# A change to a kernel

A Trainium2 kernel in raw Bass. Each change is traced through the code before it is run; then its result is given, and at the end why.

## The inputs

The reference program's inputs, by name, type and shape:

~~~text
x: float32 [32, 112, 256]
ctx_1024: float32 [32, 375, 256]
L0_attn_norm_w: float32 [256]
L0_attn_norm_b: float32 [256]
L0_attn_qkv_w: float32 [768, 256]
L0_attn_qkv_b: float32 [768]
L0_attn_proj_w: float32 [256, 256]
L0_attn_proj_b: float32 [256]
L0_xattn_w_cq: float32 [256]
L0_xattn_b_cq: float32 []
L0_xattn_w_c: float32 [256]
L0_xattn_b_c: float32 []
L0_xattn_w_q: float32 [256]
L0_xattn_b_q: float32 []
L0_xattn_W_l: float32 [256, 1024]
L0_xattn_b_l: float32 [256]
L0_ffn_gate_w: float32 [8, 256]
L0_ffn_correction_bias: float32 [8]
L0_ffn_Wg: float32 [8, 256, 128]
L0_ffn_Wu: float32 [8, 256, 128]
L0_ffn_Wd: float32 [8, 128, 256]
L0_ffn_Wg_s: float32 [256, 128]
L0_ffn_Wu_s: float32 [256, 128]
L0_ffn_Wd_s: float32 [128, 256]
~~~

## The kernel

This version passes the check below. Parts that the changes do not touch are left out, as marked.

~~~python
from contextlib import ExitStack
import numpy as np
import concourse.bass as bass
from concourse import mybir
F32 = mybir.dt.float32
F32R = mybir.dt.float32r
ALU = mybir.AluOpType
ACT = mybir.ActivationFunctionType
AX = mybir.AxisListType.X
P = 128
STREAMS = 4
LN_EPS = 1e-5
# ... lines 13 to 19 left out
def f32(ap):
    return ap.bitcast(F32)
def decoder_layer(nc, x, ctx, ctx_t, norm_w, norm_b, qkv_wt, qk_b, v_b, proj_wt, proj_b, w_cq, b_cq, w_c, b_c,
                  w_q, b_q, wl_t, b_l, gate_t, corr, wg, wu, wd, wg_s, wu_s, wd_s, ident_in, tri8_in,
                  tri4_in, diag_in, out):
    B, L, D = x.shape
    S = ctx.shape[1]
    KB = D // P
    I = wg.shape[2]
    G = STREAMS
    NGRP = B // G
    SB = 125
    NSB = S // SB
    SP_ = S + S % 2
    TOK = G * L
    PAIRS = G // 2
    ATT_SCALE = float(1.0 / np.sqrt(L))
# ... lines 37 to 47 left out
    with outer:
        bank = [outer.enter_context(nc.psum_tensor(f"bank{n}", [P, 512], F32)) for n in range(8)]
# ... lines 50 to 52 left out
        with ExitStack() as c1:
            def sb(name, shape, dt=F32):
                return c1.enter_context(nc.sbuf_tensor(name, shape, dt))
            def sem(name):
                return c1.enter_context(nc.semaphore(name))
            v_bank = bank[4:6]
            z_bank = bank[4:6]
# ... lines 60 to 73 stand in the diff
            pb_wide, bl_wide, wc_wide = sb("pb_wide", [L, D]), sb("bl_wide", [L, D]), sb("wc_wide", [L, D])
            wcq, wq = sb("wcq", [P, KB]), sb("wq", [P, KB])
            b3, b_sum = sb("b3", [L, 3]), sb("b_sum", [L, 1])
            diag = sb("diag", [L, G, G])
# ... lines 78 to 83 left out
            h_hi, h_lo = sb("h_hi", [P, KB, TOK], F32R), sb("h_lo", [P, KB, TOK], F32R)
            v_hi, v_lo = sb("v_hi", [P, KB, TOK], F32R), sb("v_lo", [P, KB, TOK], F32R)
            op_hi = [sb(f"op_hi{j}", [P, 512], F32R) for j in range(G)]
            op_lo = [sb(f"op_lo{j}", [P, 512], F32R) for j in range(G)]
            tmp = [tmp_all[:, j, :] for j in range(G)]
            smx, ssum, sinv = sb("smx", [P, G, 2]), sb("ssum", [P, G, 2]), sb("sinv", [P, G, 2])
            x1 = sb("x1", [L, G, D])
            st2, mv2, r2a, r2 = sb("st2", [L, G, 6]), sb("mv2", [L, G, 2]), sb("r2a", [L, G]), sb("r2", [L, G])
# ... lines 92 to 97 stand in the diff
            ctxtf = sb("ctxtf", [P, G, KB, S])
            ctx_hi, ctx_lo = sb("ctx_hi", [SB, G, NSB, D], F32R), sb("ctx_lo", [SB, G, NSB, D], F32R)
            ctxt_hi, ctxt_lo = sb("ctxt_hi", [P, G, KB, SP_], F32R), sb("ctxt_lo", [P, G, KB, SP_], F32R)
            smx2, ssum2, sinv2 = sb("smx2", [L, G]), sb("ssum2", [L, G]), sb("sinv2", [L, G])
# ... lines 102 to 104 left out
            b4 = sb("b4", [L, G])
            bm = sb("bm", [L, G, G])
# ... lines 107 to 116 stand in the diff
            t_h, h_hi_ok, h_lo_ok = sem("h_transposed"), sem("h_hi_ready"), sem("h_lo_ready")
            qk_mm, qk_f_ok, qk_hi_ok, qk_lo_ok = sem("qk_product"), sem("qk_biased"), sem("qk_hi_ready"), sem("qk_lo_ready")
            v_mm, v_hi_ok, v_lo_ok = sem("v_product"), sem("v_hi_ready"), sem("v_lo_ready")
            sc_mm, smx_ok, exp_ok, sinv_ok = sem("scores_product"), sem("scores_max"), sem("scores_exp"), sem("scores_inv_sum")
            w_hi_ok, w_lo_ok = sem("probs_hi_ready"), sem("probs_lo_ready")
            g_mm, g_hi_ok, g_lo_ok = sem("probs_proj_product"), sem("probs_proj_hi"), sem("probs_proj_lo")
            ao_mm, x1_ok, st2_ok, mv2_ok = sem("attention_out"), sem("x1_ready"), sem("ln2_stats"), sem("ln2_moments")
            r2a_ok, r2_ok, c_ok, x1b_ok = sem("ln2_var_eps"), sem("ln2_rstd"), sem("c_ready"), sem("x1_biased")
            rdot_ok = sem("row_term_ready")
            t_c, ct_ok, c_hi_ok, c_lo_ok = sem("c_transposed"), sem("ct_ready"), sem("c_hi_ready"), sem("c_lo_ready")
            ctw_ok, cw_hi_ok, cw_lo_ok = sem("c_weighted"), sem("cw_hi_ready"), sem("cw_lo_ready")
            cx_hi_ok, cx_lo_ok = sem("context_hi_ready"), sem("context_lo_ready")
            s_mm, smx2_ok, exp2_ok, sinv2_ok = sem("similarity"), sem("sim_max"), sem("sim_exp"), sem("sim_inv_sum")
# ... lines 130 to 132 left out
            t_x, x_hi_ok, x_lo_ok = sem("x23_transposed"), sem("x23_hi_ready"), sem("x23_lo_ready")
            t_m, mneg_ok, mexp_ok, minv_ok, mrow_ok = sem("m_transposed"), sem("m_max"), sem("m_exp"), sem("m_inv_sum"), sem("b_att_rows")
# ... lines 135 to 142 stand in the diff
            block = c1.enter_context(nc.Block())
            @block.sync
            def _(sp):
                sp.dma_start(xt[:, :, :], x_tiles[:, 0:G, :]).then_inc(x_in, 16)
                sp.dma_start(ident[:, :], ident_in).then_inc(w_in, 16)
                sp.dma_start(nw[:, :], norm_w).then_inc(w_in, 16)
                sp.dma_start(nb[:, :], norm_b).then_inc(w_in, 16)
# ... lines 150 to 168 stand in the diff
                        sp.wait_ge(hh_ok, G * (i + 1))
                        sp.wait_ge(res0_ok, G * (i + 1))
                        sp.wait_ge(w_in, 16)
                        sp.dma_start(xt[:, :, :], x_tiles[:, bass.ds(batch + G, G), :]).then_inc(x_in, 16)
                        for j in range(G):
                            sp.wait_ge(cx_lo_ok, G * i + j + 1)
                            sp.wait_ge(w_in, 16)
                            load_context(batch + G, j)
# ... lines 177 to 185 stand in the diff
                group(NGRP - 1, True)
                sp.wait_ge(x2_st, 16 * (NGRP + 1))
            @block.tensor
            def _(pe):
                pe.wait_ge(wide, 1)
                for k in range(KB):
                    pe.matmul(m_bank[0:L, :], nb_wide[:, k, :], wqkv_f[:, k, 0:2 * D], start=(k == 0), stop=(k == KB - 1))
                for half in range(KB):
                    for k in range(KB):
                        last = pe.matmul(v_bank[0][:, half:half + 1], wqkv_f[:, k, 2 * D + half * P:2 * D + (half + 1) * P],
# ... lines 196 to 202 stand in the diff
                        for k in range(KB):
                            t = pe.transpose(bank[j][:, k * L:(k + 1) * L], hh[:, j, k * P:(k + 1) * P], ident[0:L, 0:L])
# ... lines 205 to 207 left out
                def group(i, last_group):
                    ev = [G * i + j + 1 for j in range(G)]
                    for j in range(G):
                        pe.wait_ge(h_lo_ok, ev[j])
                        for k in range(KB):
                            t = slice(j * L, (j + 1) * L)
                            last = mm3(pe, bank[j][0:L, :], h_hi[:, k, t], h_lo[:, k, t], wqkv_hi[:, k, 0:2 * D],
                                       wqkv_lo[:, k, 0:2 * D], k == 0, k == KB - 1)
                        last.then_inc(qk_mm, 1)
                    def scores(j):
                        pe.wait_ge(qk_lo_ok, ev[j])
                        for half in range(KB):
                            q = slice(half * P, (half + 1) * P)
                            last = mm3(pe, bank[j][:, half * D:(half + 1) * D], op_hi[j][0:L, q], op_lo[j][0:L, q],
                                       op_hi[j][0:L, D:2 * D], op_lo[j][0:L, D:2 * D], True, True)
                        last.then_inc(sc_mm, 1)
                    def v_product(half):
                        n = slice(2 * D + half * P, 2 * D + (half + 1) * P)
                        for k in range(KB):
                            last = mm3(pe, v_bank[half][:, 0:TOK], wqkv_hi[:, k, n], wqkv_lo[:, k, n], h_hi[:, k, :], h_lo[:, k, :],
                                       k == 0, k == KB - 1)
                        last.then_inc(v_mm, 1)
                    scores(0)
                    pe.wait_ge(x2_ok, PAIRS * (i + 1))
                    v_product(0)
                    scores(1)
# ... lines 234 to 240 stand in the diff
                                n = slice(q * D + half * P, q * D + (half + 1) * P)
# ... lines 242 to 249 stand in the diff
                            n = slice(k * D, (k + 1) * D)
# ... lines 251 to 269 stand in the diff
                        for k in range(KB):
# ... lines 271 to 278 stand in the diff
                            last = pe.transpose(bank[j][0:SB, b * L:(b + 1) * L], tmp[j][0:L, b * SB:(b + 1) * SB], ident[0:L, 0:L])
                        last.then_inc(t_a, 1)
                    pe.wait_ge(m4_ok, G * (i + 1))
                    pe.transpose(m_bank[0:G, 0:L], m4[:, :], ident[0:L, 0:L]).then_inc(t_m, 1)
                    for j in range(G):
                        pe.wait_ge(a_lo_ok, ev[j])
                        for b in range(NSB):
                            t = slice(b * L, (b + 1) * L)
                            last = mm3(pe, bank[j][0:L, 0:D], op_hi[j][0:SB, t], op_lo[j][0:SB, t], ctx_hi[:, j, b, :],
                                       ctx_lo[:, j, b, :], b == 0, b == NSB - 1)
                        last.then_inc(c2q_mm, 1)
                    for j in range(2):
# ... lines 291 to 296 left out
                        if j == 0:
                            pe.transpose(m_bank[0:L, P:P + G], mrow[:, :], ident[0:G, 0:G]).then_inc(t_b, 1)
# ... lines 299 to 307 left out
                    for j in range(G):
# ... lines 309 to 311 left out
                        for k in range(2 * KB):
# ... lines 313 to 315 left out
                            if j == 0 and k == 0:
                                for h in range(KB):
                                    last = pe.transpose(m_bank[:, h * G:(h + 1) * G], q2c_row[:, h * P:(h + 1) * P], ident[0:G, 0:G])
# ... lines 319 to 322 left out
                    for j in range(G):
                        for k in range(KB):
                            last = mm3(pe, z_of(j), x4_hi[:, j, k, :], x4_lo[:, j, k, :], wl_hi[:, 3 * KB + k, :],
                                       wl_lo[:, 3 * KB + k, :], False, k == KB - 1, skip_group_check=True)
                        if j % 2:
                            last.then_inc(z_mm, 1)
                turn_h(0)
                with pe.Fori(0, NGRP - 1) as i:
                    group(i, False)
                group(NGRP - 1, True)
            @block.scalar
            def _(act):
                def residual(g):
                    act.wait_ge(x_in, 16 * (g + 1))
# ... lines 337 to 339 left out
                    for j in range(G):
                        act.activation(res[:, j, :], xt[:, j, :], ACT.Identity, bias=ln1[:, 9, j:j + 1],
                                       scale=ln1[:, 7, j:j + 1]).then_inc(res0_ok, 1)
                def context_hi(i, j):
                    act.wait_ge(cx_in[j], 32 * (i + 1))
                    act.activation(ctxt_hi[:, j, :, 0:S], ctxtf[:, j, :, :], ACT.Copy)
                    act.activation(ctx_hi[:, j, :, :], ctxf[0:SB, j, :, :], ACT.Copy).then_inc(cx_hi_ok, 1)
                def h_high(g):
                    for j in range(G):
                        act.wait_ge(t_h, G * g + j + 1)
                        act.activation(h_hi[:, :, j * L:(j + 1) * L], bank[j][:, 0:KB * L].rearrange("p (k t) -> p k t", k=KB),
                                       ACT.Copy).then_inc(h_hi_ok, 1)
                def group(i, last):
                    ev = [G * i + j + 1 for j in range(G)]
                    def qk_high(j):
                        act.wait_ge(qk_f_ok, ev[j])
                        act.activation(op_hi[j][0:L, :], tmp[j][0:L, :], ACT.Copy).then_inc(qk_hi_ok, 1)
                    def exps(j):
# ... lines 358 to 364 stand in the diff
                        act.wait_ge(sinv_ok, ev[j])
                        for half in range(KB):
# ... lines 367 to 372 stand in the diff
                    qk_high(2)
                    qk_high(3)
                    exps(0)
                    probs_high(0)
                    exps(1)
# ... lines 378 to 400 stand in the diff
                                       accum_out=ssum2[:, j:j + 1]).then_inc(exp2_ok, 1)
                    for j in range(G):
                        act.wait_ge(t_a, ev[j])
                        act.activation(op_hi[j][0:SB, 0:NSB * L], bank[j][0:SB, 0:NSB * L], ACT.Copy).then_inc(a_hi_ok, 1)
                    act.wait_ge(mneg_ok, i + 1)
                    act.activation(mexp[:, :], m_bank[0:G, 0:L], ACT.Exp, bias=mneg[:, :], accum_out=msum[:, :]).then_inc(mexp_ok, 1)
                    for j in range(G):
                        act.wait_ge(c2q_mm, ev[j])
                        act.wait_ge(sinv2_ok, ev[j])
                        act.activation(tmp[j][0:L, 0:D], bank[j][0:L, 0:D], ACT.Copy, scale=sinv2[:, j:j + 1]).then_inc(c2q_ok, 1)
                    for j in range(G):
                        act.wait_ge(t_x, ev[j])
                        act.activation(op_hi[j][:, 0:2 * KB * L], bank[j][:, 0:2 * KB * L], ACT.Copy).then_inc(x_hi_ok, 1)
# ... lines 414 to 416 left out
                    act.activation(x4_hi[:, :, :, :], x4[:, :, :, :], ACT.Copy).then_inc(x4_hi_ok, 1)
                    if not last:
                        h_high(i + 1)
                        context_hi(i + 1, 1)
# ... lines 421 to 428 stand in the diff
                    group(i, False)
                group(NGRP - 1, True)
            @block.gpsimd
            def _(pool):
# ... lines 433 to 455 left out
                def residual_bias(g):
                    for j in range(G):
                        pool.wait_ge(res0_ok, G * g + j + 1)
                        pool.tensor_tensor(res[:, j, :], res[:, j, :], pb_wide[:, :], ALU.add).then_inc(res_ok, 1)
                def context_lo(i, j):
                    pool.wait_ge(cx_hi_ok, G * i + j + 1)
                    pool.tensor_tensor(ctxt_lo[:, j, :, 0:S], ctxtf[:, j, :, :], f32(ctxt_hi[:, j, :, 0:S]), ALU.subtract)
                    pool.tensor_tensor(ctx_lo[:, j, :, :], ctxf[0:SB, j, :, :], f32(ctx_hi[:, j, :, :]), ALU.subtract).then_inc(cx_lo_ok, 1)
                def group(i, last):
                    ev = [G * i + j + 1 for j in range(G)]
                    for j in range(G):
                        pool.wait_ge(qk_hi_ok, ev[j])
                        pool.tensor_tensor(op_lo[j][0:L, :], tmp[j][0:L, :], f32(op_hi[j][0:L, :]), ALU.subtract).then_inc(qk_lo_ok, 1)
# ... lines 469 to 485 stand in the diff
                    if not last:
# ... lines 487 to 495 stand in the diff
                    group(i, False)
                group(NGRP - 1, True)
            @block.vector
            def _(dve):
                def ln1_moments(g):
                    dve.wait_ge(x_in, 16 * (g + 1))
# ... lines 502 to 509 left out
                def normalise_h(g):
# ... lines 511 to 513 left out
                    for j in range(G):
                        dve.tensor_scalar(hh[:, j, :], xt[:, j, :], mv1[:, j, 0:1], ln1[:, 6, j:j + 1], ALU.subtract,
                                          ALU.mult).then_inc(hh_ok, 1)
                def h_low(g):
                    for j in range(G):
                        dve.wait_ge(h_hi_ok, G * g + j + 1)
                        t = slice(j * L, (j + 1) * L)
                        dve.tensor_tensor(h_lo[:, :, t], bank[j][:, 0:KB * L].rearrange("p (k t) -> p k t", k=KB),
                                          f32(h_hi[:, :, t]), ALU.subtract).then_inc(h_lo_ok, 1)
                def group(i, last):
# ... lines 524 to 532 stand in the diff
                    def probs_low(j):
                        dve.wait_ge(w_hi_ok, ev[j])
                        for half in range(KB):
                            n = slice(half * D, (half + 1) * D)
                            w = dve.scalar_tensor_tensor(op_lo[j][:, n], tmp[j][:, n], sinv[:, j, half:half + 1], f32(op_hi[j][:, n]),
                                                         ALU.mult, ALU.subtract)
                        w.then_inc(w_lo_ok, 1)
                    def x1_sum(j):
                        dve.wait_ge(ao_mm, ev[j])
                        dve.tensor_tensor(x1[:, j, :], bank[j][0:L, 0:D], res[:, j, :], ALU.add).then_inc(x1_ok, 1)
                    def x1_stats(j):
                        dve.wait_ge(x1_ok, ev[j])
                        dve.bn_stats(st2[:, j, :], x1[:, j, :]).then_inc(st2_ok, 1)
                    def x1_moments(j):
                        dve.wait_ge(st2_ok, ev[j])
                        dve.tensor_copy(held[0:L, 1 + j:2 + j], mhalf[:, 0:1])
                        dve.bn_aggr(mv2[:, j, :], st2[:, j, :]).then_inc(mv2_ok, 1)
                    def c_rows(j):
# ... lines 551 to 556 stand in the diff
                    score_max(0)
# ... lines 558 to 562 left out
                    score_max(3)
# ... lines 564 to 614 stand in the diff
                        dve.reciprocal(sinv2[:, j:j + 1], ssum2[:, j:j + 1]).then_inc(sinv2_ok, 1)
                    for j in range(G):
                        if j == 1:
                            dve.wait_ge(t_m, i + 1)
                            dve.reduce_max(mneg[:, :], m_bank[0:G, 0:L], AX, negate=True).then_inc(mneg_ok, 1)
                        dve.wait_ge(a_hi_ok, ev[j])
                        dve.tensor_tensor(op_lo[j][0:SB, 0:NSB * L], bank[j][0:SB, 0:NSB * L], f32(op_hi[j][0:SB, 0:NSB * L]),
                                          ALU.subtract).then_inc(a_lo_ok, 1)
# ... lines 623 to 625 left out
                    dve.tensor_scalar(mrow[:, :], mexp[:, :], minv[:, 0:1], None, ALU.mult).then_inc(mrow_ok, 1)
                    for j in range(G):
                        dve.wait_ge(c2q_ok, ev[j])
                        dve.tensor_tensor(tmp[j][0:L, D:2 * D], tmp[j][0:L, 0:D], c[:, j, :], ALU.mult).then_inc(x3_ok, 1)
                        if j == 0 and not last:
                            ln1_moments(i + 1)
                        if j == 1:
                            dve.wait_ge(t_b, i + 1)
                            dve.tensor_copy(b4[:, :], m_bank[0:L, P:P + G]).then_inc(b4_ok, 1)
                            dve.wait_ge(b4_ok, i + 1)
                            dve.tensor_tensor(bm[:, :, :], diag[:, :, :], b4[:, :].unsqueeze(2).to_broadcast([L, G, G]),
                                              ALU.mult).then_inc(bm_ok, 1)
                    for j in range(G):
                        dve.wait_ge(x_hi_ok, ev[j])
                        dve.tensor_tensor(op_lo[j][:, 0:2 * KB * L], bank[j][:, 0:2 * KB * L], f32(op_hi[j][:, 0:2 * KB * L]),
                                          ALU.subtract).then_inc(x_lo_ok, 1)
                        if j == 1:
                            dve.wait_ge(q2c_mm, i + 1)
                            dve.tensor_copy(q2c_row[:, :], m_bank[0:G, D:2 * D]).then_inc(q2cr_ok, 1)
                    dve.wait_ge(t_q, i + 1)
                    dve.tensor_copy(q2c[:, :, :], m_bank[:, 0:KB * G].rearrange("p (k g) -> p k g", k=KB)).then_inc(q2c_ok, 1)
# ... lines 647 to 653 left out
                    dve.tensor_tensor(x4_lo[:, :, :, :], x4[:, :, :, :], f32(x4_hi[:, :, :, :]), ALU.subtract).then_inc(x4_lo_ok, 1)
# ... lines 655 to 657 left out
                    for q in range(PAIRS):
                        dve.wait_ge(z_mm, PAIRS * i + q + 1)
                        dve.tensor_tensor(x1[:, 2 * q:2 * q + 2, :], z_bank[q][0:L, :].rearrange("p (g d) -> p g d", g=2),
                                          x1[:, 2 * q:2 * q + 2, :], ALU.add).then_inc(x2_ok, 1)
# ... lines 662 to 669 left out
                dve.memset(f32(ctxt_hi[:, :, :, S:SP_]), 0.0).then_inc(consts, 1)
# ... lines 671 to 696 stand in the diff
        with ExitStack() as c2:
            def sb(name, shape, dt=F32):
                return c2.enter_context(nc.sbuf_tensor(name, shape, dt))
            def sem(name):
                return c2.enter_context(nc.semaphore(name))
            T = FFN_TILES
            g_bank, u_bank, y_bank, h_bank = bank[0:2], bank[2:4], bank[4:6], bank[6:8]
# ... lines 704 to 750 left out
            def _(sp):
# ... lines 752 to 755 left out
                def spread_cw(g, p):
# ... lines 757 to 759 left out
                    sp.dma_start(cw_wide[p][:, :, :], cw_dram[p].partition_broadcast(P)).then_inc(cw_in, 16)
# ... lines 761 to 765 left out
                sp.dma_start(corr_w[:, :], corr.partition_broadcast(P)).then_inc(wk_in, 16)
                sp.dma_start(tri8[:, :, :], tri8_in.partition_broadcast(P)).then_inc(wk_in, 16)
                sp.dma_start(tri4[:, :, :], tri4_in.partition_broadcast(P)).then_inc(wk_in, 16)
                sp.dma_start(gate_f[:, :, :], gate_t.rearrange("(k p) n -> p k n", p=P)).then_inc(wk_in, 16)
                for e in ORDER:
                    for half, (w, ws) in enumerate(((wg, wg_s), (wu, wu_s))):
                        src = ws if e == NEXP else w[e]
                        sp.dma_start(wgu_f[:, e, half, :, :], src.rearrange("(k p) n -> p k n", p=P)).then_inc(wx_in[e], 16)
# ... lines 774 to 877 left out
            def _(act):
                def h3_high(g, p):
                    for k in range(KB):
                        act.wait_ge(t_h3, KB * g + k + 1)
                        act.activation(h3_hi[p][:, k, :], h_bank[k][:, :], ACT.Copy).then_inc(h3_hi_ok, 1)
                def copy_logits(g):
                    act.wait_ge(lg_mm, g + 1)
                    act.activation(lgt[:, :], h_bank[0][0:2 * NEXP, :], ACT.Copy).then_inc(lgt_ok, 1)
                def exp_logits(g):
                    act.wait_ge(lg_ok, g + 1)
                    act.activation(den[:, :, :], lg[:, :, :], ACT.Exp, scale=-1.0).then_inc(eneg_ok, 1)
                def copy_cw(g):
# ... lines 890 to 892 left out
                    act.activation(cwt[:, :], h_bank[0][0:NEXP, :], ACT.Copy).then_inc(cwt_ok, 1)
                def split_high(n):
# ... lines 895 to 897 left out
                    act.activation(wd_hi[:, e, :], wd_f[:, e, :], ACT.Copy).then_inc(w_hi_ok, 1)
# ... lines 899 to 902 left out
                def act_high(g, p, n):
                    act.wait_ge(af_ok, NE * g + n + 1)
                    act.activation(a_hi[n % (AHEAD + 1)][:, :], af[(p + n) % 2][:, :], ACT.Copy).then_inc(a_hi_ok, 1)
# ... lines 906 to 937 left out
            def _(pool):
                def rstd(g):
# ... lines 940 to 942 left out
                    pool.tensor_tensor(r3a[:, :], mv3[:, :, 1], eps2[:, :], ALU.add).then_inc(r3a_ok, 1)
                    pool.wait_ge(r3a_ok, g + 1)
                    pool.tensor_tensor(r3[:, :], r3a[:, :], mhalf2[:, :], ALU.pow).then_inc(r3_ok, 1)
                def expert(g, p, n):
# ... lines 947 to 950 left out
                    pool.tensor_tensor(sg[b][:, :], sg[b][:, :], cw_wide[p][:, ORDER[n], :], ALU.mult).then_inc(sgw_ok, 1)
# ... lines 952 to 963 left out
            def _(dve):
# ... lines 965 to 974 left out
                def normalise(g):
# ... lines 976 to 979 left out
                    for t in range(T):
                        dve.tensor_scalar(h3[:, t, :], x2n[:, t, :], mv3[:, t, 0:1], r3[:, t:t + 1], ALU.subtract,
                                          ALU.mult).then_inc(h3_ok, 1)
                def h3_low(g, p):
                    for k in range(KB):
                        dve.wait_ge(h3_hi_ok, KB * g + k + 1)
                        dve.tensor_tensor(h3_lo[p][:, k, :], h_bank[k][:, :], f32(h3_hi[p][:, k, :]), ALU.subtract).then_inc(h3_lo_ok, 1)
                def sum_logits(g):
# ... lines 988 to 990 left out
                    dve.tensor_tensor(lg[:, :, :], lg2[:, :, 0:NEXP], lg2[:, :, NEXP:2 * NEXP], ALU.add).then_inc(lg_ok, 1)
# ... lines 992 to 1034 left out
                def product(g, p, n):
# ... lines 1036 to 1041 left out
                    dve.tensor_tensor(af[b][:, :], u_bank[b][:, :], sg[b][:, :], ALU.mult).then_inc(af_ok, 1)
# ... lines 1043 to 1100 left out
def kernel(**inputs):
# ... lines 1102 to 1104 left out
    D = a["x"].shape[2]
# ... lines 1106 to 1127 left out
~~~

## The check

Each version is built for the chip and then run in the instruction-level simulator with its race detector on. The run must end, and the outputs must be finite and agree with the reference within bounds. A version can fail by a data race, a semaphore race, a deadlock, NaN or inf, wrong values, a read of memory that it has not written, or a refusal by the build. The simulator fills memory that was never written with NaN and refuses most reads of bytes that still belong to an earlier tile. The race detector takes semaphore waits and drains, with what follows from them, as order. Queue order serves between TensorE's matmuls and transposes, except in the row-tile case below; on another engine it does not order a compute instruction's write after an earlier compute instruction's read, whatever the distance. It also counts as data races, when nothing orders them, two engines on one PSUM bank and 32-partition quadrant, reads included; two matmuls from different row tiles of one tiling mode into one bank and quadrant; and two Pool instructions in which different Q7 cores both read or both write the same 16 partitions, the cores being counted from each operand's start partition. A wait on an engine's compute instruction covers its earlier compute instructions. Most reads of SBUF or PSUM bytes last written under another tensor's name are refused, padding included.

## Change 1, to the kernel above

~~~diff
--- before.py
+++ after.py
@@ -60,14 +60,13 @@
             m_bank = bank[6]
             ctxf = sb("ctxf", [P, G, NSB, D])
             tmp_all = sb("tmp", [P, G, 512])
-            staging = ctxf[:, :, :, :].rearrange("p g b d -> p (g b d)")
-            wqkv_f = staging[:, 0:3 * KB * D].rearrange("p (k n) -> p k n", k=KB)
-            wp_f = staging[:, 3 * KB * D:4 * KB * D].rearrange("p (k n) -> p k n", k=KB)
+            assert 2 * NSB == 3 * KB
+            wqkv_f = ctxf[:, 2:4, :, :].rearrange("p g b d -> p (g b d)").rearrange("p (k n) -> p k n", k=KB)
             wl_f = tmp_all[:, :, :].rearrange("p g (k n) -> p (g k) n", n=D)
             wqkv_hi, wqkv_lo = sb("wqkv_hi", [P, KB, 3 * D], F32R), sb("wqkv_lo", [P, KB, 3 * D], F32R)
             wp_hi, wp_lo = sb("wp_hi", [P, KB, D], F32R), sb("wp_lo", [P, KB, D], F32R)
             wl_hi, wl_lo = sb("wl_hi", [P, 4 * KB, D], F32R), sb("wl_lo", [P, 4 * KB, D], F32R)
-            nw, nb = sb("nw", [P, KB]), sb("nb", [P, KB])
+            nw, nb, nwq = sb("nw", [P, KB]), sb("nb", [P, KB]), sb("nwq", [P, KB])
             nb_wide = sb("nb_wide", [P, KB, L])
             qk_bias, qk_bias0 = sb("qk_bias", [L, 2 * D]), sb("qk_bias0", [L, 2 * D])
             v_bias, v_bias0 = sb("v_bias", [P, KB]), sb("v_bias0", [P, KB])
@@ -92,6 +91,7 @@
             c = sb("c", [L, G, D])
             cwc, rdot = sb("cwc", [L, D]), sb("rdot", [L, G])
             ct = sb("ct", [P, G, KB, L])
+            wp_f = ct[:, :, :, :].rearrange("p g k t -> p (g k t)")[:, 0:KB * D].rearrange("p (k n) -> p k n", k=KB)
             c_hi, c_lo = sb("c_hi", [P, G, KB, L], F32R), sb("c_lo", [P, G, KB, L], F32R)
             ctw = sb("ctw", [P, G, KB, L])
             cw_hi, cw_lo = sb("cw_hi", [P, G, KB, L], F32R), sb("cw_lo", [P, G, KB, L], F32R)
@@ -107,10 +107,12 @@
             q2c_row, q2c = sb("q2c_row", [G, D]), sb("q2c", [P, KB, G])
             x4 = ctw
             x4_hi, x4_lo = cw_hi, cw_lo
-            w_in, x_in = sem("weights_in"), sem("x_in")
+            w_in, late_in, x_in = sem("qkv_weights_in"), sem("other_weights_in"), sem("x_in")
             cx_in = [sem(f"context{j}_in") for j in range(G)]
             wide = sem("nb_widened")
-            w_split, bias_mm, bias_ok = sem("weights_split"), sem("bias_product"), sem("bias_ready")
+            nwq_ok, qk_bias_ok = sem("q_norm_scale"), sem("qk_bias_sum")
+            w_split, w2_hi_ok, w2_split = sem("qkv_weights_split"), sem("other_weights_hi"), sem("other_weights_split")
+            bias_mm, bias_ok = sem("bias_product"), sem("bias_ready")
             consts = sem("constants_set")
             st1_ok, mv1_ok, ln1_step = sem("ln1_stats"), sem("ln1_moments"), sem("ln1_scalars")
             hh_ok, res0_ok, res_ok = sem("hh_ready"), sem("residual_scaled"), sem("residual_ready")
@@ -135,8 +137,9 @@
             t_b, b4_ok, bm_ok, q2c_mm, q2cr_ok = sem("b_att_transposed"), sem("b_att_columns"), sem("b_att_masked"), sem("q2c_product"), sem("q2c_rows")
             t_q, q2c_ok, x4_ok, x4_hi_ok, x4_lo_ok = sem("q2c_transposed"), sem("q2c_ready"), sem("x4_ready"), sem("x4_hi_ready"), sem("x4_lo_ready")
             z_mm, x2_ok = sem("z_product"), sem("x2_ready")
-            smx_raw, b_sum_ok = sem("scores_max_raw"), sem("b_sum_ready")
-            NSETUP = 17
+            b_sum_ok = sem("b_sum_ready")
+            QKV_LOADS, LATE_LOADS = 6, 11
+            QKV_SPLITS = 2 * 2 * KB
             x_tiles = x.rearrange("b t d -> t b d")
             x2_tiles = x2_dram.rearrange("(b t) d -> t b d", t=L)
             LN1_STEPS = 10
@@ -150,19 +153,21 @@
                 sp.dma_start(wqkv_f[:, :, :], qkv_wt.rearrange("(k p) n -> p k n", p=P)).then_inc(w_in, 16)
                 sp.dma_start(qk_bias0[:, :], qk_b.partition_broadcast(L)).then_inc(w_in, 16)
                 sp.dma_start(v_bias0[:, :], v_b).then_inc(w_in, 16)
-                sp.dma_start(wp_f[:, :, :], proj_wt.rearrange("(k p) n -> p k n", p=P)).then_inc(w_in, 16)
-                sp.dma_start(wl_f[:, :, :], wl_t.rearrange("(k p) n -> p k n", p=P)).then_inc(w_in, 16)
-                sp.dma_start(pb_wide[:, :], proj_b.partition_broadcast(L)).then_inc(w_in, 16)
-                sp.dma_start(bl_wide[:, :], b_l.partition_broadcast(L)).then_inc(w_in, 16)
-                sp.dma_start(wc_wide[:, :], w_c.partition_broadcast(L)).then_inc(w_in, 16)
-                sp.dma_start(wcq[:, :], w_cq).then_inc(w_in, 16)
-                sp.dma_start(wq[:, :], w_q).then_inc(w_in, 16)
-                sp.dma_start(diag[:, :, :], diag_in.partition_broadcast(L)).then_inc(w_in, 16)
-                for n, b in enumerate((b_cq, b_c, b_q)):
-                    sp.dma_start(b3[:, n:n + 1], b.partition_broadcast(L)).then_inc(w_in, 16)
                 def load_context(batch, j):
                     sp.dma_start(ctxtf[:, j, :, :], ctx_t[bass.ds(batch + j, 1)].rearrange("o (k p) s -> p (o k) s", p=P)).then_inc(cx_in[j], 16)
                     sp.dma_start(ctxf[0:SB, j, :, :], ctx[bass.ds(batch + j, 1)].rearrange("o (k p) d -> p (o k) d", p=SB)).then_inc(cx_in[j], 16)
+                sp.dma_start(wp_f[:, :, :], proj_wt.rearrange("(k p) n -> p k n", p=P)).then_inc(late_in, 16)
+                sp.dma_start(wl_f[:, :, :], wl_t.rearrange("(k p) n -> p k n", p=P)).then_inc(late_in, 16)
+                load_context(0, 0)
+                load_context(0, 1)
+                sp.dma_start(pb_wide[:, :], proj_b.partition_broadcast(L)).then_inc(late_in, 16)
+                sp.dma_start(bl_wide[:, :], b_l.partition_broadcast(L)).then_inc(late_in, 16)
+                sp.dma_start(wc_wide[:, :], w_c.partition_broadcast(L)).then_inc(late_in, 16)
+                sp.dma_start(wcq[:, :], w_cq).then_inc(late_in, 16)
+                sp.dma_start(wq[:, :], w_q).then_inc(late_in, 16)
+                sp.dma_start(diag[:, :, :], diag_in.partition_broadcast(L)).then_inc(late_in, 16)
+                for n, b in enumerate((b_cq, b_c, b_q)):
+                    sp.dma_start(b3[:, n:n + 1], b.partition_broadcast(L)).then_inc(late_in, 16)
                 def group(i, last):
                     batch = sp.snap(G * i)
                     if not last:
@@ -177,9 +182,9 @@
                     sp.wait_ge(x2_ok, PAIRS * (i + 2))
                     sp.wait_ge(w_in, 16)
                     sp.dma_start(x2_tiles[:, bass.ds(batch, G), :], x1[:, :, :]).then_inc(x2_st, 16)
-                sp.wait_ge(w_split, 2 * (KB + 2))
+                sp.wait_ge(w_split, QKV_SPLITS)
                 sp.wait_ge(bias_mm, 1)
-                for j in range(G):
+                for j in range(2, G):
                     load_context(0, j)
                 with sp.Fori(0, NGRP - 1) as i:
                     group(i, False)
@@ -196,7 +201,7 @@
                                          nb[:, k:k + 1], start=(k == 0), stop=(k == KB - 1))
                 last.then_inc(bias_mm, 1)
                 pe.wait_ge(bias_ok, 2)
-                pe.wait_ge(w_split, 2 * (KB + 2))
+                pe.wait_ge(w_split, QKV_SPLITS)
                 def turn_h(g):
                     for j in range(G):
                         pe.wait_ge(hh_ok, G * g + j + 1)
@@ -234,7 +239,8 @@
                     scores(2)
                     v_product(1)
                     scores(3)
-                    for j in range(G):
+                    pe.wait_ge(w2_split, 2)
+                    def probs_proj(j):
                         pe.wait_ge(w_lo_ok, ev[j])
                         for half in range(KB):
                             for q in range(KB):
@@ -242,8 +248,9 @@
                                 last = mm3(pe, bank[j][:, half * D:(half + 1) * D], op_hi[j][:, n], op_lo[j][:, n],
                                            wp_hi[:, q, :], wp_lo[:, q, :], q == 0, q == KB - 1)
                         last.then_inc(g_mm, 1)
-                    pe.wait_ge(v_lo_ok, KB * (i + 1))
-                    for j in range(G):
+                    def attention_out(j):
+                        if j == 0:
+                            pe.wait_ge(v_lo_ok, KB * (i + 1))
                         pe.wait_ge(g_lo_ok, ev[j])
                         t = slice(j * L, (j + 1) * L)
                         for k in range(KB):
@@ -251,19 +258,17 @@
                             last = mm3(pe, bank[j][0:L, 0:D], v_hi[:, k, t], v_lo[:, k, t], op_hi[j][:, n], op_lo[j][:, n],
                                        k == 0, k == KB - 1)
                         last.then_inc(ao_mm, 1)
-                    for j in range(G):
+                    def turn_c(j):
                         pe.wait_ge(c_ok, ev[j])
                         for k in range(KB):
                             last = pe.transpose(bank[j][:, k * L:(k + 1) * L], c[:, j, k * P:(k + 1) * P], ident[0:L, 0:L])
                         last.then_inc(t_c, 1)
                     def z_c(j):
+                        pe.wait_ge(c_lo_ok, ev[j])
                         for k in range(KB):
                             mm3(pe, z_of(j), c_hi[:, j, k, :], c_lo[:, j, k, :], wl_hi[:, k, :], wl_lo[:, k, :],
                                 k == 0 and j % 2 == 0, False, skip_group_check=True)
-                    for j in range(2):
-                        pe.wait_ge(c_lo_ok, ev[j])
-                        z_c(j)
-                    for j in range(G):
+                    def similarity(j):
                         pe.wait_ge(cw_lo_ok, ev[j])
                         pe.wait_ge(c_lo_ok, ev[j])
                         pe.wait_ge(cx_lo_ok, ev[j])
@@ -271,8 +276,26 @@
                             last = mm3(pe, bank[j][0:L, 0:SP_], cw_hi[:, j, k, :], cw_lo[:, j, k, :], ctxt_hi[:, j, k, :],
                                        ctxt_lo[:, j, k, :], k == 0, k == KB - 1)
                         last.then_inc(s_mm, 1)
-                    for j in range(2, G):
-                        z_c(j)
+                    probs_proj(0)
+                    probs_proj(1)
+                    attention_out(0)
+                    probs_proj(2)
+                    attention_out(1)
+                    probs_proj(3)
+                    attention_out(2)
+                    turn_c(0)
+                    attention_out(3)
+                    turn_c(1)
+                    z_c(0)
+                    similarity(0)
+                    turn_c(2)
+                    z_c(1)
+                    similarity(1)
+                    turn_c(3)
+                    similarity(2)
+                    similarity(3)
+                    z_c(2)
+                    z_c(3)
                     for j in range(G):
                         pe.wait_ge(exp2_ok, ev[j])
                         for b in range(NSB):
@@ -358,7 +381,7 @@
                         act.wait_ge(smx_ok, ev[j])
                         for half in range(KB):
                             n = slice(half * D, (half + 1) * D)
-                            e = act.activation(tmp[j][:, n], bank[j][:, n], ACT.Exp, bias=smx[:, j, half:half + 1], scale=ATT_SCALE,
+                            e = act.activation(tmp[j][:, n], bank[j][:, n], ACT.Exp, bias=smx[:, j, half:half + 1],
                                                accum_out=ssum[:, j, half:half + 1])
                         e.then_inc(exp_ok, 1)
                     def probs_high(j):
@@ -367,6 +390,21 @@
                             n = slice(half * D, (half + 1) * D)
                             w = act.activation(op_hi[j][:, n], tmp[j][:, n], ACT.Copy, scale=sinv[:, j, half:half + 1])
                         w.then_inc(w_hi_ok, 1)
+                    def v_high(half):
+                        act.wait_ge(v_mm, KB * i + half + 1)
+                        act.activation(v_hi[:, half, :], v_bank[half][:, 0:TOK], ACT.Identity,
+                                       bias=v_bias[:, half:half + 1]).then_inc(v_hi_ok, 1)
+                    def probs_proj_high(j):
+                        act.wait_ge(g_mm, ev[j])
+                        act.activation(op_hi[j][:, :], bank[j][:, :], ACT.Copy).then_inc(g_hi_ok, 1)
+                    def c_high(j):
+                        act.wait_ge(t_c, ev[j])
+                        tc = bank[j][:, 0:KB * L].rearrange("p (k t) -> p k t", k=KB)
+                        act.activation(ct[:, j, :, :], tc, ACT.Copy).then_inc(ct_ok, 1)
+                        act.activation(c_hi[:, j, :, :], tc, ACT.Copy).then_inc(c_hi_ok, 1)
+                    def c_weighted_high(j):
+                        act.wait_ge(ctw_ok, ev[j])
+                        act.activation(cw_hi[:, j, :, :], ctw[:, j, :, :], ACT.Copy).then_inc(cw_hi_ok, 1)
                     qk_high(0)
                     qk_high(1)
                     context_hi(i, 3)
@@ -378,23 +416,22 @@
                     exps(2)
                     probs_high(1)
                     exps(3)
+                    v_high(0)
                     probs_high(2)
+                    v_high(1)
+                    probs_proj_high(0)
                     probs_high(3)
-                    for half in range(KB):
-                        act.wait_ge(v_mm, KB * i + half + 1)
-                        act.activation(v_hi[:, half, :], v_bank[half][:, 0:TOK], ACT.Identity,
-                                       bias=v_bias[:, half:half + 1]).then_inc(v_hi_ok, 1)
-                    for j in range(G):
-                        act.wait_ge(g_mm, ev[j])
-                        act.activation(op_hi[j][:, :], bank[j][:, :], ACT.Copy).then_inc(g_hi_ok, 1)
-                    for j in range(G):
-                        act.wait_ge(t_c, ev[j])
-                        tc = bank[j][:, 0:KB * L].rearrange("p (k t) -> p k t", k=KB)
-                        act.activation(ct[:, j, :, :], tc, ACT.Copy).then_inc(ct_ok, 1)
-                        act.activation(c_hi[:, j, :, :], tc, ACT.Copy).then_inc(c_hi_ok, 1)
-                    for j in range(G):
-                        act.wait_ge(ctw_ok, ev[j])
-                        act.activation(cw_hi[:, j, :, :], ctw[:, j, :, :], ACT.Copy).then_inc(cw_hi_ok, 1)
+                    probs_proj_high(1)
+                    probs_proj_high(2)
+                    c_high(0)
+                    probs_proj_high(3)
+                    c_high(1)
+                    c_weighted_high(0)
+                    c_high(2)
+                    c_weighted_high(1)
+                    c_high(3)
+                    c_weighted_high(2)
+                    c_weighted_high(3)
                     for j in range(G):
                         act.wait_ge(smx2_ok, ev[j])
                         act.activation(tmp[j][0:L, 0:S], bank[j][0:L, 0:S], ACT.Exp, bias=smx2[:, j:j + 1],
@@ -421,8 +458,10 @@
                         context_hi(i + 1, 2)
                         residual(i + 1)
                 residual(0)
+                act.wait_ge(late_in, 32)
+                act.activation(wp_hi[:, :, :], wp_f[:, :, :], ACT.Copy)
+                act.activation(wl_hi[:, :, :], wl_f[:, :, :], ACT.Copy).then_inc(w2_hi_ok, 1)
                 h_high(0)
-                act.wait_ge(bias_ok, 2)
                 for j in range(3):
                     context_hi(0, j)
                 with act.Fori(0, NGRP - 1) as i:
@@ -469,17 +508,25 @@
                     context_lo(i, 2)
                     residual_bias(i)
                     context_lo(i, 3)
-                    for j in range(G):
+                    def rstd2(j):
                         pool.wait_ge(mv2_ok, ev[j])
                         pool.tensor_tensor(r2a[:, j:j + 1], mv2[:, j, 1:2], eps[:, j:j + 1], ALU.add).then_inc(r2a_ok, 1)
                         pool.wait_ge(r2a_ok, ev[j])
                         pool.tensor_tensor(r2[:, j:j + 1], r2a[:, j:j + 1], mhalf[:, j:j + 1], ALU.pow).then_inc(r2_ok, 1)
-                    for j in range(G):
+                    def c_weighted(j):
                         pool.wait_ge(ct_ok, ev[j])
                         pool.tensor_tensor(pheld[:, j:j + 1], one[:, 0:1], one[:, 0:1], ALU.add)
                         for k in range(KB):
                             w = pool.tensor_scalar(ctw[:, j, k, :], ct[:, j, k, :], wcq[:, k:k + 1], wq[:, k:k + 1], ALU.mult, ALU.add)
                         w.then_inc(ctw_ok, 1)
+                    rstd2(0)
+                    rstd2(1)
+                    rstd2(2)
+                    c_weighted(0)
+                    rstd2(3)
+                    c_weighted(1)
+                    c_weighted(2)
+                    c_weighted(3)
                     for j in range(G):
                         pool.wait_ge(c_ok, ev[j])
                         pool.tensor_tensor(x1[:, j, :], x1[:, j, :], bl_wide[:, :], ALU.add).then_inc(x1b_ok, 1)
@@ -487,9 +534,9 @@
                         ln1_scalars(i + 1)
                         context_lo(i + 1, 0)
                         context_lo(i + 1, 1)
-                pool.wait_ge(w_in, 16 * (NSETUP))
                 pool.wait_ge(consts, 6)
                 ln1_scalars(0)
+                pool.wait_ge(late_in, 16 * LATE_LOADS)
                 context_lo(0, 0)
                 context_lo(0, 1)
                 with pool.Fori(0, NGRP - 1) as i:
@@ -524,9 +571,7 @@
                     ev = [G * i + j + 1 for j in range(G)]
                     def score_max(j):
                         dve.wait_ge(sc_mm, ev[j])
-                        dve.reduce_max(ssum[:, j, :], bank[j][:, :].rearrange("p (h k) -> p h k", h=KB), AX).then_inc(smx_raw, 1)
-                        dve.wait_ge(smx_raw, ev[j])
-                        dve.tensor_scalar(smx[:, j, :], ssum[:, j, :], -ATT_SCALE, None, ALU.mult).then_inc(smx_ok, 1)
+                        dve.reduce_max(smx[:, j, :], bank[j][:, :].rearrange("p (h k) -> p h k", h=KB), AX, negate=True).then_inc(smx_ok, 1)
                     def inv_sum(j):
                         dve.wait_ge(exp_ok, ev[j])
                         dve.reciprocal(sinv[:, j, :], ssum[:, j, :]).then_inc(sinv_ok, 1)
@@ -551,6 +596,20 @@
                         dve.wait_ge(r2_ok, ev[j])
                         dve.wait_ge(mv2_ok, ev[j])
                         dve.tensor_scalar(c[:, j, :], x1[:, j, :], mv2[:, j, 0:1], r2[:, j:j + 1], ALU.subtract, ALU.mult).then_inc(c_ok, 1)
+                    def v_low(half):
+                        dve.wait_ge(v_hi_ok, KB * i + half + 1)
+                        dve.scalar_tensor_tensor(v_lo[:, half, :], v_bank[half][:, 0:TOK], v_bias[:, half:half + 1],
+                                                 f32(v_hi[:, half, :]), ALU.add, ALU.subtract).then_inc(v_lo_ok, 1)
+                    def probs_proj_low(j):
+                        dve.wait_ge(g_hi_ok, ev[j])
+                        dve.tensor_tensor(op_lo[j][:, :], bank[j][:, :], f32(op_hi[j][:, :]), ALU.subtract).then_inc(g_lo_ok, 1)
+                    def c_low(j):
+                        dve.wait_ge(c_hi_ok, ev[j])
+                        dve.tensor_tensor(c_lo[:, j, :, :], bank[j][:, 0:KB * L].rearrange("p (k t) -> p k t", k=KB),
+                                          f32(c_hi[:, j, :, :]), ALU.subtract).then_inc(c_lo_ok, 1)
+                    def c_weighted_low(j):
+                        dve.wait_ge(cw_hi_ok, ev[j])
+                        dve.tensor_tensor(cw_lo[:, j, :, :], ctw[:, j, :, :], f32(cw_hi[:, j, :, :]), ALU.subtract).then_inc(cw_lo_ok, 1)
                     for j in range(G):
                         dve.wait_ge(qk_mm, ev[j])
                         dve.tensor_tensor(tmp[j][0:L, :], bank[j][0:L, :], qk_bias[:, :], ALU.add).then_inc(qk_f_ok, 1)
@@ -564,51 +623,51 @@
                     inv_sum(2)
                     probs_low(1)
                     inv_sum(3)
+                    v_low(0)
                     probs_low(2)
+                    v_low(1)
+                    probs_proj_low(0)
                     probs_low(3)
-                    for half in range(KB):
-                        dve.wait_ge(v_hi_ok, KB * i + half + 1)
-                        dve.scalar_tensor_tensor(v_lo[:, half, :], v_bank[half][:, 0:TOK], v_bias[:, half:half + 1],
-                                                 f32(v_hi[:, half, :]), ALU.add, ALU.subtract).then_inc(v_lo_ok, 1)
-                    for j in range(G):
-                        dve.wait_ge(g_hi_ok, ev[j])
-                        dve.tensor_tensor(op_lo[j][:, :], bank[j][:, :], f32(op_hi[j][:, :]), ALU.subtract).then_inc(g_lo_ok, 1)
                     dve.wait_ge(res_ok, G * (i + 1))
                     dve.wait_ge(x2_st, 16 * (i + 1))
+                    probs_proj_low(1)
                     x1_sum(0)
+                    probs_proj_low(2)
+                    x1_stats(0)
                     x1_sum(1)
-                    x1_stats(0)
+                    x1_moments(0)
                     x1_stats(1)
-                    x1_moments(0)
+                    probs_proj_low(3)
+                    x1_moments(1)
                     x1_sum(2)
-                    x1_moments(1)
+                    c_rows(0)
                     x1_stats(2)
+                    c_rows(1)
+                    x1_moments(2)
                     x1_sum(3)
-                    c_rows(0)
-                    x1_moments(2)
+                    c_low(0)
                     x1_stats(3)
-                    c_rows(1)
+                    c_rows(2)
                     x1_moments(3)
-                    c_rows(2)
+                    c_low(1)
+                    c_weighted_low(0)
                     c_rows(3)
-                    for j in range(G):
-                        dve.wait_ge(c_hi_ok, ev[j])
-                        dve.tensor_tensor(c_lo[:, j, :, :], bank[j][:, 0:KB * L].rearrange("p (k t) -> p k t", k=KB),
-                                          f32(c_hi[:, j, :, :]), ALU.subtract).then_inc(c_lo_ok, 1)
-                    for j in range(G):
+                    c_low(2)
+                    c_weighted_low(1)
+                    c_low(3)
+                    c_weighted_low(2)
+                    c_weighted_low(3)
+                    for j in range(G):
+                        dve.wait_ge(s_mm, ev[j])
+                        dve.reduce_max(smx2[:, j:j + 1], bank[j][0:L, 0:S], AX, negate=True).then_inc(smx2_ok, 1)
+                        dve.wait_ge(c_ok, ev[j])
                         if j:
                             dve.wait_ge(rdot_ok, ev[j - 1])
-                        else:
-                            dve.wait_ge(c_ok, ev[G - 1])
                         dve.scalar_tensor_tensor(cwc[:, :], c[:, j, :], 1.0, wc_wide[:, :], ALU.mult, ALU.mult,
                                                  accum_out=rdot[:, j:j + 1]).then_inc(rdot_ok, 1)
-                        dve.wait_ge(cw_hi_ok, ev[j])
-                        dve.tensor_tensor(cw_lo[:, j, :, :], ctw[:, j, :, :], f32(cw_hi[:, j, :, :]), ALU.subtract).then_inc(cw_lo_ok, 1)
-                    for j in range(G):
-                        dve.wait_ge(s_mm, ev[j])
-                        dve.reduce_max(smx2[:, j:j + 1], bank[j][0:L, 0:S], AX, negate=True).then_inc(smx2_ok, 1)
                     for j in range(G):
                         dve.wait_ge(smx2_ok, ev[j])
+                        dve.wait_ge(rdot_ok, ev[j])
                         dve.scalar_tensor_tensor(m4[:, j:j + 1], rdot[:, j:j + 1], b_sum[:, 0:1], smx2[:, j:j + 1], ALU.add,
                                                  ALU.subtract).then_inc(m4_ok, 1)
                         dve.wait_ge(exp2_ok, ev[j])
@@ -671,26 +730,33 @@
                 dve.memset(f32(ctxt_lo[:, :, :, S:SP_]), 0.0).then_inc(consts, 1)
                 dve.wait_ge(consts, 6)
                 ln1_moments(0)
-                dve.wait_ge(w_in, 16 * (NSETUP))
+                dve.wait_ge(w_in, 16 * QKV_LOADS)
                 dve.tensor_copy(nb_wide[:, :, :], nb[:, :].unsqueeze(2).to_broadcast([P, KB, L])).then_inc(wide, 1)
+                dve.tensor_scalar(nwq[:, :], nw[:, :], ATT_SCALE, None, ALU.mult).then_inc(nwq_ok, 1)
+                dve.wait_ge(nwq_ok, 1)
+                parts = [(slice(0, D), nwq), (slice(D, 3 * D), nw)]
+                for k in range(KB):
+                    for n, scale in parts:
+                        dve.tensor_scalar(wqkv_hi[:, k, n], wqkv_f[:, k, n], scale[:, k:k + 1], None, ALU.mult).then_inc(w_split, 1)
                 normalise_h(0)
+                dve.wait_ge(w_split, QKV_SPLITS // 2)
                 for k in range(KB):
-                    dve.tensor_scalar(wqkv_hi[:, k, :], wqkv_f[:, k, :], nw[:, k:k + 1], None, ALU.mult).then_inc(w_split, 1)
-                dve.tensor_copy(wp_hi[:, :, :], wp_f[:, :, :]).then_inc(w_split, 1)
-                dve.tensor_copy(wl_hi[:, :, :], wl_f[:, :, :]).then_inc(w_split, 1)
-                dve.wait_ge(w_split, KB + 2)
-                for k in range(KB):
-                    dve.scalar_tensor_tensor(wqkv_lo[:, k, :], wqkv_f[:, k, :], nw[:, k:k + 1], f32(wqkv_hi[:, k, :]), ALU.mult,
-                                             ALU.subtract).then_inc(w_split, 1)
-                dve.tensor_tensor(wp_lo[:, :, :], wp_f[:, :, :], f32(wp_hi[:, :, :]), ALU.subtract).then_inc(w_split, 1)
-                dve.tensor_tensor(wl_lo[:, :, :], wl_f[:, :, :], f32(wl_hi[:, :, :]), ALU.subtract).then_inc(w_split, 1)
+                    for n, scale in parts:
+                        dve.scalar_tensor_tensor(wqkv_lo[:, k, n], wqkv_f[:, k, n], scale[:, k:k + 1], f32(wqkv_hi[:, k, n]),
+                                                 ALU.mult, ALU.subtract).then_inc(w_split, 1)
+                dve.wait_ge(bias_mm, 1)
+                dve.tensor_tensor(qk_bias[:, :], m_bank[0:L, :], qk_bias0[:, :], ALU.add).then_inc(qk_bias_ok, 1)
+                dve.tensor_tensor(v_bias[:, :], v_bank[0][:, 0:KB], v_bias0[:, :], ALU.add).then_inc(bias_ok, 1)
+                dve.wait_ge(qk_bias_ok, 1)
+                dve.tensor_scalar(qk_bias[:, 0:D], qk_bias[:, 0:D], ATT_SCALE, None, ALU.mult).then_inc(bias_ok, 1)
+                h_low(0)
+                dve.wait_ge(bias_ok, 2)
+                dve.wait_ge(w2_hi_ok, 1)
+                dve.tensor_tensor(wp_lo[:, :, :], wp_f[:, :, :], f32(wp_hi[:, :, :]), ALU.subtract).then_inc(w2_split, 1)
+                dve.tensor_tensor(wl_lo[:, :, :], wl_f[:, :, :], f32(wl_hi[:, :, :]), ALU.subtract).then_inc(w2_split, 1)
+                dve.wait_ge(late_in, 16 * LATE_LOADS)
                 dve.reduce_sum(b_sum[:, :], b3[:, :], AX).then_inc(b_sum_ok, 1)
                 dve.wait_ge(b_sum_ok, 1)
-                dve.wait_ge(bias_mm, 1)
-                dve.tensor_tensor(qk_bias[:, :], m_bank[0:L, :], qk_bias0[:, :], ALU.add).then_inc(bias_ok, 1)
-                dve.tensor_tensor(v_bias[:, :], v_bank[0][:, 0:KB], v_bias0[:, :], ALU.add).then_inc(bias_ok, 1)
-                dve.wait_ge(bias_ok, 2)
-                h_low(0)
                 with dve.Fori(0, NGRP - 1) as i:
                     group(i, False)
                 group(NGRP - 1, True)
~~~

### Trace

1. The diff, in order.
 - Views: `wqkv_f` moves to `ctxf[:, 2:4]`, `nwq` is new, and `wp_f` becomes a view of `ct`.
 - Semaphores: `late_in`, `nwq_ok`, `qk_bias_ok`, `w2_hi_ok` and `w2_split` are added, `smx_raw` is dropped, and `QKV_LOADS, LATE_LOADS = 6, 11` with `QKV_SPLITS = 2*2*KB`.
 - SP: late weights go on `late_in`, contexts 0 and 1 load early, and 2 and 3 load after the split.
 - PE: waits on `QKV_SPLITS` and `w2_split`. Its middle section becomes functions interleaved over `bank[j]`.
 - ACT: `exps` loses its scale, the middle is interleaved, and setup splits `wp`/`wl` after `late_in >= 32`.
 - Pool: `rstd2` and `c_weighted` are interleaved, and the `late_in` wait is moved.
 - DVE: `score_max` is one instruction, the middle is interleaved, `rdot` moves behind `smx2`, and setup is reordered.

2. Views. Does `wqkv_f` fit? The 2·D = 512 columns of a bank give D = 256 and KB = 2. The assertion then needs NSB = 3. `ctxf[:, 2:4]` holds 2·3·256 = 1536 elements and `wqkv_f` needs 2·768 = 1536. Contexts 0 and 1 write `ctxf[:, 0:2]`, which is disjoint. Contexts 2 and 3 overwrite the staging after `w_split` 8 and `bias_mm` 1, which cover the DVE splits and the PE bias products. That closes it, and the name is `ctxf` throughout.

3. Counts. The `w_in` loads are `ident`, `nw`, `nb`, `wqkv_f`, `qk_bias0` and `v_bias0`, so 6. The `late_in` loads are `wp_f`, `wl_f`, `pb_wide`, `bl_wide`, `wc_wide`, `wcq`, `wq`, `diag` and three `b3`, so 11. Splits: KB·2 = 4 high and 4 low, so 8, and the middle wait is 4. All agree.

4. Does anything overwrite `wp_f` (in `ct`) before its readers are done? The first `ct` write is `c_high(0)` after `t_c`, which follows PE's `pe.wait_ge(w2_split, 2)`. `w2_split` follows the DVE low splits, and those follow `w2_hi_ok` from ACT. That chain orders both readers.

5. Does the first write of `tmp` race with the reads of `wl_f`? The group's first DVE write to `tmp[j]` waits only `qk_mm`, which does not pass through `w2_split`. DVE queue order would not serve. But after the `wl_lo` instruction stands `dve.reduce_sum(b_sum...).then_inc(b_sum_ok, 1)` and `dve.wait_ge(b_sum_ok, 1)`. A wait on an engine's compute instruction covers its earlier compute instructions, so the `wl_lo` read is closed. ACT's read is covered by `w2_hi_ok`.

6. `act.wait_ge(late_in, 32)`: can other loads meet it? Eleven loads raise `late_in` by 16 each with no wait between them. The Trainium skill's DMA page says completion is not FIFO per issuing engine and that a shared semaphore's count can be filled by a later DMA. So early increments of `pb_wide` and `wcq`, say, can help bring 32 while part of `wp_f` or `wl_f` has not landed. This is a possible semaphore race; the later full waits of 16·11 come after the reads. It is noted for ranking.

7. `score_max`: `smx` = −max of scores whose q half is scaled. `nwq` scales the weights, and `qk_bias[:, 0:D]` is multiplied by `ATT_SCALE` after the sum. The bias product reads unscaled `wqkv_f`, so the scale enters once. `exps` then has no scale. The arithmetic agrees. `nwq_ok` and `qk_bias_ok` order the DVE read-after-writes.

8. `rdot`: `cwc` writes are ordered by `rdot_ok` of j−1, and the `m4` loop waits `rdot_ok` at `ev[j]`. That closes.

9. Interleaving in group 0, first part, `ev = [1,2,3,4]`. PE `probs_proj(0)` needs `w_lo_ok` 1 from DVE `probs_low(0)`, issued earlier. ACT `probs_proj_high(0)` needs `g_mm` 1, which is available. DVE `probs_proj_low(0)` needs `g_hi_ok` 1, and then `probs_low(3)` needs `w_hi_ok` 4 from ACT `probs_high(3)`, which stands after `probs_proj_high(0)`. `v_low` follows `v_high`. PE `attention_out(0)` needs `v_lo_ok` 2 and `g_lo_ok` 1. So this part flows.

10. Second part: does it flow too? The new ACT order is `probs_proj_high(1)`, `probs_proj_high(2)`, `c_high(0)`, `probs_proj_high(3)`, `c_high(1)`. The new DVE order, assembled from added and kept lines, is `probs_proj_low(1)`, `x1_sum(0)`, `probs_proj_low(2)`, `x1_stats(0)`, `x1_sum(1)`, `x1_moments(0)`, `x1_stats(1)`, `probs_proj_low(3)`, `x1_moments(1)`, `x1_sum(2)`, `c_rows(0)`. The PE order is `probs_proj(3)`, `attention_out(2)`, `turn_c(0)`, `attention_out(3)`.

11. Values there. DVE at `probs_proj_low(3)` executes `dve.wait_ge(g_hi_ok, ev[j])`, that is `g_hi_ok >= 4`. ACT has given 3, by `probs_proj_high(0..2)`. The fourth comes from `probs_proj_high(3)`, behind `c_high(0)`, which waits `act.wait_ge(t_c, ev[j])`, `t_c >= 1`. The only increment of `t_c` is in `turn_c`, and `turn_c(0)` waits `pe.wait_ge(c_ok, ev[j])`, `c_ok >= 1`. `c_ok` is raised only by `c_rows`, and `c_rows(0)` stands after `probs_proj_low(3)` on DVE.

12. Can another increment break the loop? `t_c`, `c_ok` and `g_hi_ok` each start at 0 in group 0, and the printed lines give each one producer. The streams are in order per engine: DVE waits for ACT, ACT for PE, PE for DVE. The cycle does not depend on timing. PE itself gets as far as `turn_c(0)`: `attention_out(2)` needs `g_lo_ok` 3, which `probs_proj_low(2)` gives.

13. Pool briefly: `rstd2(0..2)` then `c_weighted(0)`. `rstd2(2)` needs `mv2_ok` 3 from `x1_moments(2)`, which DVE issues after `c_rows(1)`. `c_rows(0)` needs only `r2_ok` 1. There is no cycle from Pool.

14. Ranking. The cycle of steps 10 to 12 is met in the first group on every schedule. The `late_in` wait of step 6 is met earlier in program order, but the wrong landing is only possible, so it might be reported instead as a semaphore race. The forecast is a hang: DVE at `g_hi_ok >= 4`, ACT at `t_c >= 1`, PE at `c_ok >= 1`.

Verdict before the run: it deadlocks (chance of passing: 3 in 100).

### Result

The version failed with a semaphore race.

~~~text
SemaphoreRace: Activation (I-1021) waits for semaphore $102 other_weights_in >= 32, which can be met by SP (I-59) (incremented it to 16), SP (I-60) (incremented it to 32) and also by SP (I-72) (incremented it to 160), SP (I-73) (incremented it to 176): on hardware the wait may pass after either.
~~~

## Trying a fix

Step 6 found it: Activation's `late_in` wait for 32 counts I-59 and I-60, yet I-72 and I-73, reaching 160 and 176, can fill it. Only all 11 loads, 176, prove both weights landed. Steps 10 to 12 prove a separate cycle; `probs_proj_high(3)` must precede `c_high(0)`.

~~~diff
--- before.py
+++ after.py
@@ -424,6 +424,6 @@
                     probs_proj_high(1)
                     probs_proj_high(2)
+                    probs_proj_high(3)
                     c_high(0)
-                    probs_proj_high(3)
                     c_high(1)
                     c_weighted_high(0)
@@ -459,5 +459,5 @@
                         residual(i + 1)
                 residual(0)
-                act.wait_ge(late_in, 32)
+                act.wait_ge(late_in, 16 * LATE_LOADS)
                 act.activation(wp_hi[:, :, :], wp_f[:, :, :], ACT.Copy)
                 act.activation(wl_hi[:, :, :], wl_f[:, :, :], ACT.Copy).then_inc(w2_hi_ok, 1)
~~~

At 176 no `late_in` increment is left over, and SP issues all eleven loads before its first wait, so the longer wait cannot block. With the swap, `g_hi_ok` reaches 4 from `g_mm` 4 without `t_c`; DVE then reaches `c_rows(0)`. The later interleaving was followed to `similarity(3)` without a cycle. The remaining risk is a data race in the reordered middle or in left-out lines, which neither fault let the run reach. Chance of passing: 82 in 100.

The patched version passed the check.

The run confirms that both hunks together pass the check; it does not prove the swap alone, and the patched version was not run on a chip. The swap is one way to open the cycle, and "must precede" holds only for the printed DVE order: moving `probs_proj_low(3)` behind `c_rows(0)` on DVE would open it too. Waiting for `16 * LATE_LOADS` cures the race but adds more order than needed: ACT's rounding of `wp_f` and `wl_f` now also waits for nine loads it does not read. A semaphore of their own for the two weight loads, waited for at 32, would cure the race without that extra order.

## Why change 1 failed

When a wait counts DMA loads, an increment that it did not count and that can still be in flight is safe only if it is ordered after the wait or after the counted increments; the other nine loads were neither. The passing kernel waited for all of `w_in`, `16 * (NSETUP)`. A chip could be harmed: the Trainium skill's DMA page says completion is not FIFO per issuing engine, so ACT could round unlanded `wp_f`. For the swap, waits that close a cycle over in-order engine streams can never be met.

The trace in hindsight. Step 6 reached the fault and quoted its line. Step 14 went wrong in its ranking: because the wrong landing is "only possible", it put the hang above the race. The check does not need a bad landing to occur. It fails when, beside the counted DMA loads, an increment that can still be in flight is ordered neither after them nor after the wait, and `act.wait_ge(late_in, 32)` stands in ACT's setup, before `group`.

Step 6's remark that the full waits "come after the reads" is loose: Pool's `pool.wait_ge(late_in, 16 * LATE_LOADS)` is not ordered after ACT's reads. That changes nothing, since it does not guard them.

The second fault, steps 10 to 12, holds by the code, but no run showed it: the first run ended in the race, and the patched version already had `probs_proj_high(3)` before `c_high(0)`.

To carry over. When a change waits for part of the DMA loads that share one semaphore, compare the waited value with the total that can be in flight. If it is smaller and nothing orders the other loads after the counted ones or after the wait, the wait itself fails the check, whatever order the loads land in, so rank it above faults further along the program.
